# A change to a kernel

A Trainium2 kernel in raw Bass. Each change is traced through the code before it is run; then its result is given, and at the end why.

## The inputs

From the reference program:

~~~python
kernel_name = 'mk_dlrm_tower_d1_rec_r8_f8fbd5'
~~~

The reference program's inputs, by name, type and shape:

~~~text
r_dense_x: float32 [512, 128]
ids: int32 [512, 26]
tbl_0: float32 [1000, 128]
tbl_1: float32 [1250, 128]
tbl_2: float32 [12500, 128]
tbl_3: float32 [125000, 128]
tbl_4: float32 [1250, 128]
tbl_5: float32 [1000, 128]
tbl_6: float32 [1250, 128]
tbl_7: float32 [1250, 128]
tbl_8: float32 [1000, 128]
tbl_9: float32 [12500, 128]
tbl_10: float32 [1250, 128]
tbl_11: float32 [12500, 128]
tbl_12: float32 [1000, 128]
tbl_13: float32 [12500, 128]
tbl_14: float32 [12500, 128]
tbl_15: float32 [1000, 128]
tbl_16: float32 [12500, 128]
tbl_17: float32 [12500, 128]
tbl_18: float32 [12500, 128]
tbl_19: float32 [1000, 128]
tbl_20: float32 [1250, 128]
tbl_21: float32 [1000, 128]
tbl_22: float32 [1250, 128]
tbl_23: float32 [1250, 128]
tbl_24: float32 [1000, 128]
tbl_25: float32 [1250, 128]
W_top1: float32 [479, 512]
b_top1: float32 [512]
W_top2: float32 [512, 256]
b_top2: float32 [256]
W_top3: float32 [256, 1]
~~~

## The kernel

This version passes the check below. Lines that stand in the diff are not repeated here, as marked.

~~~python
from contextlib import ExitStack
import concourse.bass as bass
from concourse import mybir
F32 = mybir.dt.float32
F32R = mybir.dt.float32r
I32 = mybir.dt.int32
ALU = mybir.AluOpType
ACT = mybir.ActivationFunctionType
P = 128
B, D = 512, 128
FIELDS = 26
VECS = FIELDS + 1
QUAD = 32
TILES = B // P
PICKED = [0, 5, 8, 12, 15, 19, 21, 24]
# ... lines 16 to 52 stand in the diff
        def sb(name, shape, dt=F32):
            return ctx.enter_context(nc.sbuf_tensor(name, shape, dt))
        def pb(name, shape):
            return ctx.enter_context(nc.psum_tensor(name, shape, F32))
# ... lines 57 to 201 stand in the diff
                        pool.indirect_dma_start(
                            rows[:, t % 2, p - AHEAD, :], None, tables[f][:, :],
                            bass.IndirectOffsetOnAxis(ap=idx[:, t, f:f + 1], axis=0),
                        ).then_inc(s_rows[t % 2][k], 16)
        @block.scalar
        def _(act):
            def copy(dst, src):
                return act.activation(dst, src, ACT.Copy)
            def high_part(k):
                act.wait_ge(s_tbl[k], 16)
                if k >= 2:
# ... lines 213 to 431 stand in the diff
    import concourse.bacc as bacc
    from concourse.bass_utils import run_bass_kernel_spmd as run
    nc = bacc.Bacc("TRN2", target_bir_lowering=False, num_devices=1)
    arrays = {}
    def give(name, a):
        arrays[name] = np.ascontiguousarray(a)
        return nc.dram_tensor(name, a.shape, mybir.dt.from_np(arrays[name].dtype), kind="ExternalInput").ap()
    w1 = np.asarray(inputs["W_top1"])
# ... lines 440 to 455 stand in the diff
    return run(nc, [arrays], core_ids=[0]).results[0]["y"]
~~~

## The check

Each version is built for the chip and then run in the instruction-level simulator with its race detector on. The run must end, and the outputs must be finite and agree with the reference within bounds. A version can fail by a data race, a semaphore race, a deadlock, NaN or inf, wrong values, a read of memory that it has not written, or a refusal by the build. The simulator fills memory that was never written with NaN and refuses most reads of bytes that still belong to an earlier tile.

## Change 1, to the kernel above

~~~diff
--- before.py
+++ after.py
@@ -16,37 +16,33 @@
 SMALL = 1000
 ROWS_EACH = 8
 PADDED = P * ROWS_EACH
-PARTS = 2
 HALF = ROWS_EACH // 2
-BY_DVE = ROWS_EACH - 1
+QUARTERS = 4
+K = len(PICKED)
+BY_ACT = [2, 1, 2, 1, 2, 1, 2, 1]
+BY_DVE = [ROWS_EACH - n for n in BY_ACT]
+SQUARES = [sum(BY_ACT[:k]) for k in range(K + 1)]
 GATHERED = [f for f in range(FIELDS) if f not in PICKED]
-K = len(PICKED)
 ORDER = [FIELDS] + PICKED + GATHERED
 AHEAD = K + 1
-BLOCKS = [list(range(k, min(k + 4, VECS))) for k in range(AHEAD, VECS, 4)]
-NB = len(BLOCKS)
-FIRST = ([("lookup", k) for k in range(3)]
-         + [("block", 0), ("lookup", 3), ("block", 1), ("block", 2), ("lookup", 4), ("block", 3)]
-         + [("lookup", k) for k in range(5, K - 1)] + [("block", k) for k in range(4, NB)] + [("lookup", K - 1)])
+DUPS = QUAD - (VECS - 1)
+SLOTS = DUPS + VECS
+COLS = VECS - 1
 GROUP = P // QUAD
 GROUPS = P // GROUP
-STEPS = VECS // GROUP
-BARE = VECS - GROUP * STEPS
-FIRSTS = VECS - 1
-LOW = BARE - 1
-LOW_ROWS = VECS + LOW
-HOME = GROUP - 1
-COLS = VECS - 1
-SPARE = QUAD - FIRSTS
-SPARES = ([(q, FIRSTS, range(STEPS)) for q in range(HOME)]
-          + [(HOME, FIRSTS, range(LOW, STEPS)), (HOME, LOW_ROWS, range(LOW))])
-XROWS = sum((QUAD - r) * len(js) for _, r, js in SPARES)
-FILL = 16
-FILLS = GROUPS // FILL
+STEPS = 5
+MAIN = VECS - GROUP * STEPS
+LOW_STEPS = 3
+LOWS = [(3, 1), (2, 1 + LOW_STEPS)]
+BLOCKS = [[9, 10], [11, 12, 13, 14], [15, 16, 17, 18], [19, 20, 21, 22], [23, 24, 25, 26]]
+NB = len(BLOCKS)
+TP = 3
+FIRST = ([("lookup", 0), ("lookup", 1), ("block", 0), ("block", 1), ("lookup", 2), ("block", 2), ("lookup", 3),
+          ("block", 3), ("lookup", 4), ("block", 4)] + [("lookup", k) for k in range(5, K)])
+BEFORE = 2
 WARM = 10
-TP = 3
 N1, N2 = 512, 256
-C1, C2 = N1 // P, N2 // P
+C1 = N1 // P
 def build(nc, x_t, ids, picked_ids, picked_tables, tables, w1, b1, w2, b2, w3, out):
     ids_v = ids.rearrange("(p t) f -> p t f", t=TILES)
     with ExitStack() as ctx:
@@ -57,145 +53,139 @@
         def sem(name):
             return ctx.enter_context(nc.semaphore(name))
         row_no = sb("row_no", [P, ROWS_EACH])
-        last_row = sb("last_row", [P, 1])
+        neg_row = sb("neg_row", [P, ROWS_EACH])
+        ids_i = sb("ids_i", [K, B], I32)
+        ids_r = sb("ids_r", [K, B], F32R)
+        pick = sb("pick", [K, K, P], F32R)
         off = sb("off", [P, 2, B])
-        ids_all = sb("ids_all", [P, K, B], I32)
         tbl = sb("tbl", [P, K, ROWS_EACH, D])
         hot = sb("hot", [P, 2, ROWS_EACH, B], F32R)
-        part = sb("part", [P, 2, PARTS, ROWS_EACH, D], F32R)
-        found = sb("found", [D, AHEAD, B])
+        part = sb("part", [P, 2, 2, ROWS_EACH, D], F32R)
         ident = sb("ident", [P, P])
         idx = sb("idx", [P, TILES, FIELDS], I32)
         rows = sb("rows", [P, 2, VECS - AHEAD, D])
-        xt = sb("xt", [D, P, QUAD])
-        zt = sb("zt", [P, STEPS, P])
-        w1_sb = sb("w1_sb", [P, STEPS, N1])
+        xs = sb("xs", [D, B])
+        xt = sb("xt", [D, B, SLOTS])
+        zt = sb("zt", [P, TILES, STEPS, P])
+        w1_sb = sb("w1_sb", [P, STEPS + 1, N1])
         w2_sb = sb("w2_sb", [P, C1, N2])
-        w3_sb = sb("w3_sb", [P, C2])
+        w3_sb = sb("w3_sb", [P, N2])
         b1_sb = sb("b1_sb", [P, C1])
-        b2_sb = sb("b2_sb", [P, C2])
+        b2_sb = sb("b2_sb", [1, N2])
+        ones = sb("ones", [1, P])
         h1 = sb("h1", [P, C1, P])
-        h2 = sb("h2", [P, C2, P])
+        h2 = sb("h2", [P, N2])
         y_sb = sb("y_sb", [P, TILES])
         tp = pb("tp", [P, TP, 4, P])
-        gram = pb("gram", [P, FILLS, 4 * P])
+        gram = pb("gram", [P, GROUPS, QUAD])
         hid = pb("hid", [P, 2, 4, P])
-        ps2 = pb("ps2", [P, 4, P])
+        ps2 = pb("ps2", [P, B])
+        def dve_ids(k):
+            half = GROUPS // 2
+            return gram[:, half * (k % 2):half * (k % 2 + 1), :].rearrange("p g v -> p (g v)")
         def lookup_bank(k):
-            return hid[:, (k + K) % 2, :, :].rearrange("d a b -> d (a b)")
+            return hid[:, k % 2, :, :].rearrange("d a b -> d (a b)")
         def chunk(c):
             return hid[:, c % 2, c // 2, :]
-        def sample_grams(s, rows, f):
-            return gram[QUAD * s:QUAD * s + rows, f, 0:FILL * COLS].rearrange("p (g v) -> p g v", v=COLS)
-        s_pool = sem("pool_cleared")
+        s_no = sem("row_no_ready")
         s_zero = sem("ident_zeroed")
         s_ident = sem("ident_ready")
-        s_no = sem("row_no_ready")
-        s_pad = sem("pads_zeroed")
-        s_ids = [sem(f"picked_ids_in_{k}") for k in range(K)]
+        s_pick = sem("pick_ready")
+        s_ones = sem("ones_ready")
+        s_picked = sem("picked_ids_in")
+        s_ids = sem("picked_ids_converted")
+        s_spread_v = sem("ids_spread_for_dve")
+        s_spread_a = sem("ids_spread_for_act")
         s_tbl = [sem(f"picked_table_in_{k}") for k in range(K)]
         s_hot = sem("one_hot_ready")
         s_off = sem("distance_ready")
-        s_last = sem("last_one_hot_ready")
+        s_last = sem("last_one_hots_ready")
         s_hi = sem("high_part_ready")
         s_lo = sem("low_part_ready")
         s_look = sem("looked_up")
         s_found = sem("found_copied")
         s_idx = sem("idx_in")
         s_dense = sem("dense_in")
-        s_spare = sem("spare_rows_in")
+        s_dense_xt = sem("dense_in_xt")
         s_rows = [[sem(f"rows_in_{i}_{k}") for k in range(NB)] for i in range(2)]
         s_w1 = sem("w1_in")
         s_w2 = sem("w2_in")
         s_small = sem("w3_and_biases_in")
-        s_tr = [sem(f"transposed_{k}") for k in range(NB)]
+        s_pool = sem("pool_passed")
         s_warm = sem("warmed_up")
-        s_xt = sem("xt_blocks_ready")
-        s_xp = sem("xt_picked_ready")
+        s_tr = [sem(f"transposed_in_bank_{i}") for i in range(TP)]
+        s_xt = [sem(f"bank_{i}_in_xt") for i in range(TP)]
         s_gram = sem("gram_ready")
-        s_low_a = sem("low_pairs_copied_act")
-        s_low_v = sem("low_pairs_copied_dve")
+        s_main_a = sem("main_rows_copied_act")
+        s_main_v = sem("main_rows_copied_dve")
         s_za = sem("z_copied_act")
         s_zv = sem("z_copied_dve")
         s_l1 = sem("layer1_ready")
         s_h1 = sem("h1_ready")
         s_l2 = sem("layer2_ready")
-        s_h2 = sem("h2_ready")
-        s_l3 = sem("layer3_ready")
         s_y = sem("y_ready")
         s_out = sem("out_written")
         block = ctx.enter_context(nc.Block())
         gathers = [16 * len(blk) for blk in BLOCKS]
+        def place(t, k):
+            n = NB * t + k
+            return n % TP, n // TP + 1
         def xt_block(eng, copy, t, k):
             blk = BLOCKS[k]
-            eng.wait_ge(s_tr[k], t + 1)
-            copy(xt[:, :, blk[0]:blk[-1] + 1], tp[:, k % TP, 0:len(blk), :].rearrange("d f b -> d b f")
-                 ).then_inc(s_xt, 1)
-        def z_copies(eng, copy, t, f, samples, low_done, done):
-            eng.wait_ge(s_gram, FILLS * t + (f + 1))
-            b0, b1 = GROUP * FILL * f, GROUP * FILL * (f + 1)
-            for s in samples:
-                last = copy(
-                    zt[QUAD * HOME:QUAD * HOME + LOW_ROWS, 0:LOW, b0 + s:b1:GROUP].rearrange("p j g -> p g j"),
-                    sample_grams(s, LOW_ROWS, f)[:, :, 0:LOW])
-            last.then_inc(low_done, 1)
+            i, n = place(t, k)
+            eng.wait_ge(s_tr[i], n)
+            copy(xt[:, P * t:P * (t + 1), DUPS + blk[0]:DUPS + blk[-1] + 1],
+                 tp[:, i, 0:len(blk), :].rearrange("d f b -> d b f")).then_inc(s_xt[i], 1)
+        def z_copies(eng, copy, t, samples, main_done, done):
+            eng.wait_ge(s_gram, t + 1)
             for q in range(GROUP):
-                if q == HOME:
-                    eng.wait_ge(low_done, FILLS * t + (f + 1))
                 for s in samples:
                     last = copy(
-                        zt[QUAD * q:QUAD * q + FIRSTS, :, b0 + s:b1:GROUP].rearrange("p j g -> p g j"),
-                        sample_grams(s, FIRSTS, f)[:, :, BARE - 1 + q:COLS:GROUP])
+                        zt[QUAD * q:QUAD * (q + 1), t, :, QUAD * s:QUAD * (s + 1)],
+                        gram[QUAD * s:QUAD * (s + 1), :, MAIN - 1 + q:COLS:GROUP].rearrange("p g j -> p j g"))
+            last.then_inc(main_done, 1)
+            eng.wait_ge(main_done, t + 1)
+            for q, v in LOWS:
+                for s in samples:
+                    last = copy(
+                        zt[QUAD * q:QUAD * q + DUPS, t, 0:LOW_STEPS, QUAD * s:QUAD * (s + 1)],
+                        gram[QUAD * s:QUAD * s + DUPS, :, v - 1:v - 1 + LOW_STEPS].rearrange("p g j -> p j g"))
             last.then_inc(done, 1)
-        def picked_id_loads(eng, k):
-            eng.dma_start(ids_all[:, k, :],
-                          picked_ids[k:k + 1, :].to_broadcast([P, B])).then_inc(s_ids[k], 16)
-        def picked_table_loads(eng, k):
-            eng.dma_start(tbl[:, k],
-                          picked_tables[k].rearrange("(p c) d -> p c d", c=ROWS_EACH)).then_inc(s_tbl[k], 16)
-        def spare_rows(eng, t):
-            n = 0
-            for q, r, js in SPARES:
-                m = (QUAD - r) * len(js)
-                eng.dma_start(zt[QUAD * q + r:QUAD * (q + 1), js[0]:js[-1] + 1, :],
-                              x_t[n:n + m, t, :].rearrange("(i j) b -> i j b", j=len(js))).then_inc(s_spare, 16)
-                n += m
         @block.sync
         def _(sp):
+            def table_load(k):
+                sp.dma_start(tbl[:, k], picked_tables[k].rearrange("(p c) d -> p c d", c=ROWS_EACH)
+                             ).then_inc(s_tbl[k], 16)
             sp.dma_start(idx[:, :, :], ids_v).then_inc(s_idx, 16)
-            picked_table_loads(sp, 0)
-            for k in range(1, K):
-                picked_id_loads(sp, k)
-                picked_table_loads(sp, k)
-            sp.dma_start(found[:, 0, :], x_t[0:D].rearrange("d t b -> d (t b)")).then_inc(s_dense, 16)
-            for to, small in ((w3_sb, w3), (b1_sb, b1), (b2_sb, b2)):
+            for k in range(3):
+                table_load(k)
+            sp.dma_start(xs[:, :], x_t).then_inc(s_dense, 16)
+            for k in range(3, K):
+                table_load(k)
+            for to, small in ((w3_sb, w3.to_broadcast([P, N2])), (b1_sb, b1), (b2_sb, b2)):
                 sp.dma_start(to[:, :], small).then_inc(s_small, 16)
-            for t in range(1, TILES):
-                if t == 1:
-                    spare_rows(sp, 0)
-                    for j in range(STEPS):
-                        sp.dma_start(w1_sb[:, j, :], w1[:, j, :]).then_inc(s_w1, 16)
-                    sp.dma_start(w2_sb[:, :, :], w2.rearrange("(c p) n -> p c n", p=P)).then_inc(s_w2, 16)
-                sp.wait_ge(s_l1, C1 * t)
-                spare_rows(sp, t)
-            sp.wait_ge(s_y, TILES + 1)
+            for j in range(STEPS + 1):
+                sp.dma_start(w1_sb[:, j, :], w1[:, j, :]).then_inc(s_w1, 16)
+            sp.dma_start(w2_sb[:, :, :], w2.rearrange("(c p) n -> p c n", p=P)).then_inc(s_w2, 16)
+            sp.wait_ge(s_y, TILES)
             sp.dma_start(out.rearrange("(p t) o -> p (t o)", t=TILES), y_sb[:, :]).then_inc(s_out, 16)
             sp.wait_ge(s_out, 16)
         @block.gpsimd
         def _(pool):
-            pool.iota(row_no[:, :], [[1, ROWS_EACH]], base=0, channel_multiplier=ROWS_EACH,
-                      allow_small_or_imprecise_dtypes=True).then_inc(s_no, 1)
-            pool.iota(last_row[:, :], [[1, 1]], base=1 - ROWS_EACH, channel_multiplier=-ROWS_EACH,
-                      allow_small_or_imprecise_dtypes=True).then_inc(s_no, 1)
             pool.memset(ident[:, :], 0.0).then_inc(s_zero, 1)
             pool.wait_ge(s_zero, 1)
             pool.affine_select(out=ident[:, :], in_=ident[:, :], compare_op=ALU.not_equal, fill=1.0,
                                base=0, pattern=[[-1, P]], channel_multiplier=1).then_inc(s_ident, 1)
+            pool.iota(row_no[:, :], [[1, ROWS_EACH]], base=0, channel_multiplier=ROWS_EACH,
+                      allow_small_or_imprecise_dtypes=True).then_inc(s_no, 1)
+            pool.iota(neg_row[:, :], [[-1, ROWS_EACH]], base=0, channel_multiplier=-ROWS_EACH,
+                      allow_small_or_imprecise_dtypes=True).then_inc(s_no, 1)
             pool.wait_ge(s_idx, 16)
             for t in range(TILES):
                 for k, blk in enumerate(BLOCKS):
                     if t >= 2:
-                        pool.wait_ge(s_tr[k], t - 1)
+                        i, n = place(t - 2, k)
+                        pool.wait_ge(s_tr[i], n)
                         pool.sem_inc(s_pool, 1)
                     for p in blk:
                         f = ORDER[p]
@@ -213,219 +203,221 @@
                     act.wait_ge(s_look, k - 1)
                 for half in (slice(0, HALF), slice(HALF, ROWS_EACH)):
                     copy(part[:, k % 2, 0, half], tbl[:, k, half]).then_inc(s_hi, 1)
-            def last_one_hot(k):
-                act.wait_ge(s_ids[k], 16)
-                act.activation(off[:, k % 2, :], ids_all[:, k, :], ACT.Square,
-                               bias=last_row[:, :]).then_inc(s_off, 1)
-                act.wait_ge(s_off, k + 1)
+            def last_one_hots(k):
+                act.wait_ge(s_spread_a, k + 1)
                 if k >= 2:
                     act.wait_ge(s_look, k - 1)
-                act.activation(hot[:, k % 2, BY_DVE, :], off[:, k % 2, :], ACT.Relu,
-                               bias=1.0, scale=-1.0).then_inc(s_last, 1)
-            picked_id_loads(act, 0)
+                for n, c in enumerate(range(BY_DVE[k], ROWS_EACH)):
+                    act.activation(off[:, n, :], ps2[:, :], ACT.Square, bias=neg_row[:, c:c + 1]).then_inc(s_off, 1)
+                for n, c in enumerate(range(BY_DVE[k], ROWS_EACH)):
+                    act.wait_ge(s_off, SQUARES[k] + n + 1)
+                    made = act.activation(hot[:, k % 2, c, :], off[:, n, :], ACT.Relu, bias=1.0, scale=-1.0)
+                made.then_inc(s_last, 1)
+            def found(k):
+                act.wait_ge(s_look, k + 1)
+                v = k + 1
+                if v < DUPS:
+                    copy(xt[:, :, v], lookup_bank(k))
+                copy(xt[:, :, DUPS + v], lookup_bank(k)).then_inc(s_found, 1)
+            def dense():
+                act.wait_ge(s_dense, 16)
+                copy(xt[:, :, 0], xs[:, :])
+                copy(xt[:, :, DUPS], xs[:, :]).then_inc(s_dense_xt, 1)
+            act.dma_start(ids_i[:, :], picked_ids).then_inc(s_picked, 16)
+            act.wait_ge(s_picked, 16)
+            copy(ids_r[:, :], ids_i[:, :]).then_inc(s_ids, 1)
             act.wait_ge(s_no, 2)
-            act.sem_inc(s_h1, 1)
-            act.sem_inc(s_y, 1)
-            for k in range(2):
-                last_one_hot(k)
-                high_part(k)
+            last_one_hots(0)
+            high_part(0)
+            high_part(1)
+            last_one_hots(1)
             for what, k in FIRST:
                 if what == "block":
                     xt_block(act, copy, 0, k)
                     continue
-                act.wait_ge(s_look, k + 1)
-                if k == K - 1:
-                    copy(xt[:, :, K], lookup_bank(k)[:, 0:P]).then_inc(s_xp, 1)
-                copy(found[:, k + 1, :], lookup_bank(k)).then_inc(s_found, 1)
-                if k == K - 2:
-                    act.wait_ge(s_found, K - 1)
-                    act.wait_ge(s_dense, 16)
-                    copy(xt[:, :, VECS:LOW_ROWS].rearrange("d b k -> d k b"), found[:, 0:LOW, 0:P])
-                    copy(xt[:, :, 0:K].rearrange("d b k -> d k b"), found[:, 0:K, 0:P])
+                found(k)
                 if k + 2 < K:
                     high_part(k + 2)
-                    last_one_hot(k + 2)
-            act.wait_ge(s_found, K)
+                    last_one_hots(k + 2)
+                if k == 4:
+                    dense()
             act.wait_ge(s_small, 48)
-            def ahead(t):
-                copy(xt[:, :, VECS:LOW_ROWS].rearrange("d b k -> d k b"), found[:, 0:LOW, bass.ds(t * P, P)])
-                copy(xt[:, :, 0:AHEAD].rearrange("d b k -> d k b"),
-                     found[:, :, bass.ds(t * P, P)]).then_inc(s_xp, 1)
-            def z_fills(t):
-                for f in range(FILLS):
-                    z_copies(act, copy, t, f, (0, 1), s_low_a, s_za)
-            def hidden(t):
+            for t in range(TILES):
+                z_copies(act, copy, t, (0, 1), s_main_a, s_za)
+                if t + 1 < TILES:
+                    xt_block(act, copy, t + 1, 0)
                 for c in range(C1):
                     act.wait_ge(s_l1, C1 * t + (c + 1))
                     act.activation(h1[:, c, :], chunk(c), ACT.Relu, bias=b1_sb[:, c:c + 1]).then_inc(s_h1, 1)
-                act.wait_ge(s_l2, t + 1)
-                for c in range(C2):
-                    act.activation(h2[:, c, :], ps2[:, c, :], ACT.Relu, bias=b2_sb[:, c:c + 1]).then_inc(s_h2, 1)
-            def results(t):
-                act.wait_ge(s_l3, t + 1)
-                copy(y_sb[:, bass.ds(t, 1)], ps2[:, C2, 0:1]).then_inc(s_y, 1)
-            z_fills(0)
-            with act.Fori(0, TILES - 1) as t:
-                ahead(t + 1)
-                hidden(t)
-                z_fills(t + 1)
-                results(t)
-            hidden(TILES - 1)
-            results(TILES - 1)
+                if t + 1 < TILES:
+                    xt_block(act, copy, t + 1, 2)
+                    xt_block(act, copy, t + 1, 4)
         @block.vector
         def _(dve):
-            dve.memset(xt[:, :, LOW_ROWS:QUAD], 0.0).then_inc(s_pad, 1)
-            dve.wait_ge(s_no, 1)
-            def one_hot(k):
-                dve.wait_ge(s_ids[k], 16)
+            dve.memset(ones[:, :], 1.0).then_inc(s_ones, 1)
+            dve.wait_ge(s_ident, 1)
+            dve.tensor_copy(pick[:, :, :], ident[0:K, 0:K].rearrange("a (b o) -> a b o", o=1).to_broadcast([K, K, P])
+                            ).then_inc(s_pick, 1)
+            dve.wait_ge(s_no, 2)
+            def low_quarter(k, n):
+                here = slice(n * ROWS_EACH // QUARTERS, (n + 1) * ROWS_EACH // QUARTERS)
+                dve.wait_ge(s_hi, 2 * k + 1 + n // 2)
+                dve.tensor_tensor(part[:, k % 2, 1, here], tbl[:, k, here], part[:, k % 2, 0, here],
+                                  ALU.subtract).then_inc(s_lo, 1)
+            def table(k):
+                dve.wait_ge(s_spread_v, k + 1)
                 if k >= 2:
                     dve.wait_ge(s_look, k - 1)
-                for c in range(BY_DVE):
-                    made = dve.tensor_scalar(hot[:, k % 2, c, :], ids_all[:, k, :],
-                                             row_no[:, c:c + 1], None, ALU.is_equal)
-                    if c in (HALF - 1, BY_DVE - 1):
+                n = 0
+                for c in range(BY_DVE[k]):
+                    made = dve.tensor_scalar(hot[:, k % 2, c, :], dve_ids(k), row_no[:, c:c + 1], None, ALU.is_equal)
+                    if c in (HALF - 1, BY_DVE[k] - 1):
                         made.then_inc(s_hot, 1)
-            def low_part(k):
-                dve.wait_ge(s_hi, 2 * k + 2)
-                dve.tensor_tensor(part[:, k % 2, 1], tbl[:, k], part[:, k % 2, 0],
-                                  ALU.subtract).then_inc(s_lo, 1)
-            def z_fills(t):
-                for f in range(FILLS):
-                    z_copies(dve, dve.tensor_copy, t, f, (2, 3), s_low_v, s_zv)
-            def tile(t):
-                dve.wait_ge(s_gram, FILLS * t)
-                for k in range(NB):
-                    xt_block(dve, dve.tensor_copy, t, k)
-                dve.wait_ge(s_l1, C1 * t)
-                z_fills(t)
+                    if c >= HALF:
+                        low_quarter(k, n)
+                        n += 1
+                while n < QUARTERS:
+                    low_quarter(k, n)
+                    n += 1
             for k in range(K):
-                one_hot(k)
-                low_part(k)
-            z_fills(0)
-            with dve.Fori(1, TILES) as t:
-                tile(t)
+                table(k)
+            dve.wait_ge(s_small, 48)
+            for t in range(TILES):
+                z_copies(dve, dve.tensor_copy, t, (2, 3), s_main_v, s_zv)
+                if t + 1 < TILES:
+                    xt_block(dve, dve.tensor_copy, t + 1, 1)
+                dve.wait_ge(s_l2, t + 1)
+                dve.scalar_tensor_tensor(h2[:, :], ps2[:, 0:N2], 0.0, w3_sb[:, :], ALU.max, ALU.mult,
+                                         accum_out=y_sb[:, t:t + 1]).then_inc(s_y, 1)
+                if t + 1 < TILES:
+                    xt_block(dve, dve.tensor_copy, t + 1, 3)
         @block.tensor
         def _(pe):
+            def spread_for_dve(k):
+                if k >= 2:
+                    pe.wait_ge(s_hot, 2 * (k - 1))
+                pe.matmul(dve_ids(k), pick[:, k, :], ids_r[:, :], start=True, stop=True).then_inc(s_spread_v, 1)
+            def spread_for_act(k):
+                if k >= 1:
+                    pe.wait_ge(s_off, SQUARES[k])
+                pe.matmul(ps2[:, :], pick[:, k, :], ids_r[:, :], start=True, stop=True).then_inc(s_spread_a, 1)
             def lookup(k):
                 i = k % 2
                 if k >= 2:
                     pe.wait_ge(s_found, k - 1)
-                for n in range(PARTS):
+                for n in range(2):
                     for c in range(ROWS_EACH):
                         if n == 0 and c in (0, HALF):
                             pe.wait_ge(s_hi, 2 * k + 1 + c // HALF)
                             pe.wait_ge(s_hot, 2 * k + 1 + c // HALF)
-                        if n == 0 and c == BY_DVE:
+                        if n == 0 and c == BY_DVE[k]:
                             pe.wait_ge(s_last, k + 1)
-                        if n == 1 and c == 0:
-                            pe.wait_ge(s_lo, k + 1)
+                        if n == 1 and c % (ROWS_EACH // QUARTERS) == 0:
+                            pe.wait_ge(s_lo, QUARTERS * k + 1 + c * QUARTERS // ROWS_EACH)
                         last = pe.matmul(lookup_bank(k), part[:, i, n, c, :], hot[:, i, c, :],
-                                         start=n == 0 and c == 0, stop=n == PARTS - 1 and c == ROWS_EACH - 1)
+                                         start=n == 0 and c == 0, stop=n == 1 and c == ROWS_EACH - 1)
                 last.then_inc(s_look, 1)
-            def transposes(t, k, follows):
+            def transposes(t, k):
+                i, n = place(t, k)
                 pe.wait_ge(s_rows[t % 2][k], gathers[k] * (t // 2 + 1))
-                if k >= TP:
-                    pe.wait_ge(s_xt, NB * t + (k - TP + 1))
-                elif follows:
-                    pe.wait_ge(s_xt, NB * t)
-                for i, p in enumerate(BLOCKS[k]):
-                    last = pe.transpose(tp[:, k % TP, i, :], rows[:, t % 2, p - AHEAD, :], ident[:, :])
-                last.then_inc(s_tr[k], 1)
-            def products(f):
-                for g in range(FILL):
+                if n > 1:
+                    pe.wait_ge(s_xt[i], n - 1)
+                for at, p in enumerate(BLOCKS[k]):
+                    last = pe.transpose(tp[:, i, at, :], rows[:, t % 2, p - AHEAD, :], ident[:, :])
+                last.then_inc(s_tr[i], 1)
+            def products(t):
+                for k in range(NB):
+                    i, n = place(t, k)
+                    pe.wait_ge(s_xt[i], n)
+                if t >= 1:
+                    pe.wait_ge(s_za, t)
+                    pe.wait_ge(s_zv, t)
+                for g in range(GROUPS):
                     for s in range(GROUP):
-                        b = (f * FILL + g) * GROUP + s
-                        last = pe.matmul(
-                            gram[QUAD * s:QUAD * s + LOW_ROWS, f, g * COLS:(g + 1) * COLS],
-                            xt[:, b, 0:LOW_ROWS], xt[:, b, 1:VECS], start=True, stop=True,
-                            tile_position=(0, QUAD * s))
+                        b = P * t + QUAD * s + g
+                        last = pe.matmul(gram[QUAD * s:QUAD * (s + 1), g, 0:COLS], xt[:, b, 0:QUAD],
+                                         xt[:, b, DUPS + 1:SLOTS], start=True, stop=True,
+                                         tile_position=(0, QUAD * s))
                 last.then_inc(s_gram, 1)
-            def layer1(c):
+            def layer1(t, c):
+                pe.matmul(chunk(c), w1_sb[:, STEPS, P * c:P * (c + 1)], xs[:, P * t:P * (t + 1)],
+                          start=True, stop=False)
                 for j in range(STEPS):
-                    last = pe.matmul(chunk(c), w1_sb[:, j, c * P:(c + 1) * P], zt[:, j, :],
-                                     start=j == 0, stop=j == STEPS - 1)
+                    last = pe.matmul(chunk(c), w1_sb[:, j, P * c:P * (c + 1)], zt[:, t, j, :],
+                                     start=False, stop=j == STEPS - 1)
                 last.then_inc(s_l1, 1)
             def layer2(t, j):
-                pe.wait_ge(s_h1, C1 * t + (j + 2))
-                for c in range(C2):
-                    last = pe.matmul(ps2[:, c, :], w2_sb[:, j, c * P:(c + 1) * P], h1[:, j, :],
-                                     start=j == 0 and c == 0, stop=j == C1 - 1, skip_group_check=True)
+                if j == 0:
+                    if t >= 1:
+                        pe.wait_ge(s_y, t)
+                    pe.matmul(ps2[:, 0:N2], ones[:, :], b2_sb[:, :], start=True, stop=False)
+                pe.wait_ge(s_h1, C1 * t + j + 1)
+                last = pe.matmul(ps2[:, 0:N2], h1[:, j, :], w2_sb[:, j, :], start=False, stop=j == C1 - 1)
                 if j == C1 - 1:
                     last.then_inc(s_l2, 1)
-            def layer3(t):
-                pe.wait_ge(s_h2, C2 * t + C2)
-                for c in range(C2):
-                    last = pe.matmul(ps2[:, C2, 0:1], h2[:, c, :], w3_sb[:, c:c + 1],
-                                     start=c == 0, stop=c == C2 - 1)
-                last.then_inc(s_l3, 1)
-            def open_products(t):
-                pe.wait_ge(s_xt, NB * t + NB)
-                pe.wait_ge(s_xp, t + 1)
-                for f in range(FILLS):
-                    products(f)
-            def layers(t, following):
-                steps = iter(following)
-                for _ in range(TP):
-                    next(steps, None)
-                pe.wait_ge(s_spare, 16 * len(SPARES) * t + 16 * len(SPARES))
-                for done in (s_za, s_zv):
-                    pe.wait_ge(done, FILLS * t + FILLS)
-                layer1(0)
-                layer1(1)
-                pe.wait_ge(s_y, t + 1)
-                for j in range(2, C1):
-                    layer2(t, j - 2)
-                    layer1(j)
-                    next(steps, None)
+            pe.wait_ge(s_ident, 1)
+            for n in range(WARM):
+                last = pe.matmul(hid[:, 0, n % 4, :], ident[:, :], ident[:, :], start=True, stop=True)
+            last.then_inc(s_warm, 1)
+            pe.wait_ge(s_warm, 1)
+            pe.wait_ge(s_pick, 1)
+            pe.wait_ge(s_ids, 1)
+            spread_for_dve(0)
+            spread_for_act(0)
+            spread_for_dve(1)
+            for what, k in FIRST:
+                if what == "block":
+                    transposes(0, k)
+                    continue
+                if k + 1 < K:
+                    spread_for_act(k + 1)
+                lookup(k)
+                if k + 2 < K:
+                    spread_for_dve(k + 2)
+            pe.wait_ge(s_found, K)
+            pe.wait_ge(s_dense_xt, 1)
+            for t in range(TILES):
+                products(t)
+                if t + 1 < TILES:
+                    for k in range(BEFORE):
+                        transposes(t + 1, k)
+                if t == 0:
+                    pe.wait_ge(s_ones, 1)
+                    pe.wait_ge(s_w1, 16 * (STEPS + 1))
+                    pe.wait_ge(s_w2, 16)
+                    pe.wait_ge(s_small, 48)
+                pe.wait_ge(s_za, t + 1)
+                pe.wait_ge(s_zv, t + 1)
+                layer1(t, 0)
+                layer1(t, 1)
+                for c in range(2, C1):
+                    layer2(t, c - 2)
+                    layer1(t, c)
                 layer2(t, C1 - 2)
                 layer2(t, C1 - 1)
-                for _ in steps:
-                    pass
-            pe.wait_ge(s_ident, 1)
-            for n in range(WARM):
-                last = pe.matmul(ps2[:, n % 4, :], ident[:, :], ident[:, :], start=True, stop=True)
-            last.then_inc(s_warm, 1)
-            for what, k in FIRST:
-                if what == "lookup":
-                    lookup(k)
-                else:
-                    transposes(0, k, False)
-            pe.wait_ge(s_pad, 1)
-            pe.wait_ge(s_warm, 1)
-            pe.wait_ge(s_found, K - 1)
-            open_products(0)
-            pe.wait_ge(s_found, K)
-            pe.wait_ge(s_w1, 16 * STEPS)
-            pe.wait_ge(s_w2, 16)
-            pe.wait_ge(s_small, 48)
-            for t in range(TILES - 1):
-                layers(t, (transposes(t + 1, k, True) for k in range(NB)))
-                open_products(t + 1)
-                layer3(t)
-            layers(TILES - 1, ())
-            layer3(TILES - 1)
-def pair_rows():
+                if t + 1 < TILES:
+                    for k in range(BEFORE, NB):
+                        transposes(t + 1, k)
+def weight_rows():
     row = {}
     for i in range(VECS):
         for j in range(i + 1, VECS):
             row[i, j] = len(row)
     pairs = len(row)
-    out = [[pairs + D] * STEPS for _ in range(P)]
+    out = [[pairs + D] * (STEPS + 1) for _ in range(P)]
     def pair(a, b):
         return row[min(ORDER[a], ORDER[b]), max(ORDER[a], ORDER[b])]
     for q in range(GROUP):
         for j in range(STEPS):
-            for r in range(min(FIRSTS, BARE + GROUP * j + q)):
-                out[QUAD * q + r][j] = pair(r, BARE + GROUP * j + q)
-    for j in range(LOW):
-        for i in range(j + 1):
-            out[QUAD * HOME + VECS + i][j] = pair(i, j + 1)
-    n = 0
-    for q, r0, js in SPARES:
-        for r in range(r0, QUAD):
-            for j in js:
-                out[QUAD * q + r][j] = pairs + min(n, D)
-                n += 1
+            v = MAIN + GROUP * j + q
+            for r in range(min(v, VECS - 1)):
+                out[QUAD * q + DUPS + r][j] = pair(r, v)
+    for q, first in LOWS:
+        for j in range(LOW_STEPS):
+            for r in range(first + j):
+                out[QUAD * q + r][j] = pair(r, first + j)
+    for d in range(D):
+        out[d][STEPS] = pairs + d
     return out
 def kernel(**inputs):
     import numpy as np
@@ -440,16 +432,16 @@
     padded = np.concatenate([w1, np.zeros((1, N1), w1.dtype)])
     ids, x = np.asarray(inputs["ids"]), np.asarray(inputs["r_dense_x"])
     args = [
-        give("x_t", np.concatenate([x, np.zeros((B, XROWS - D), x.dtype)], 1).reshape(P, TILES, XROWS).transpose(2, 1, 0)),
+        give("x_t", x.reshape(P, TILES, D).transpose(2, 1, 0).reshape(D, B)),
         give("ids", ids),
         give("picked_ids", ids.reshape(P, TILES, FIELDS)[:, :, PICKED].transpose(2, 1, 0).reshape(K, B)),
         give("picked_tables", np.stack([np.pad(np.asarray(inputs[f"tbl_{f}"]), ((0, PADDED - SMALL), (0, 0))) for f in PICKED])),
         {f: give(f"tbl_{f}", inputs[f"tbl_{f}"]) for f in GATHERED},
-        give("w1", padded[np.array(pair_rows())]),
+        give("w1", padded[np.array(weight_rows())]),
         give("b1", np.asarray(inputs["b_top1"]).reshape(C1, P).T),
         give("w2", inputs["W_top2"]),
-        give("b2", np.asarray(inputs["b_top2"]).reshape(C2, P).T),
-        give("w3", np.asarray(inputs["W_top3"]).reshape(C2, P).T),
+        give("b2", np.asarray(inputs["b_top2"]).reshape(1, N2)),
+        give("w3", np.asarray(inputs["W_top3"]).reshape(1, N2)),
     ]
     out = nc.dram_tensor("y", (B, 1), F32, kind="ExternalOutput").ap()
     build(nc, *args, out)
~~~

### Trace

1. The diff, hunk by hunk.
- Constants: `DUPS`, `SLOTS`, `STEPS = 5`, `MAIN`, `LOWS`, per-lookup `BY_ACT`/`BY_DVE`/`SQUARES`, explicit `BLOCKS` and `FIRST`.
- Buffers: `ids_all`, `found` and `last_row` go. `neg_row`, `ids_i`, `ids_r`, `pick`, `xs`, `ones` come. `xt` becomes `[D, B, SLOTS]`, `zt` holds all tiles, and `w3_sb`/`b2_sb` hold rows of 256.
- PSUM: `gram` is `[P, 32, 32]`, `ps2` is `[P, 512]`, and `hid` and `tp` keep their shapes.
- Semaphores: spread, per-bank `s_tr`/`s_xt`, and main-row ones.
- Helpers: `place`, `xt_block` and `z_copies` change. The spare rows go.
- Sync: loads of `xs`, tables, small weights, and six `w1` pieces.
- GpSimd: `neg_row` iota, gather wait through `place`.
- Scalar: id conversion, one or two one-hots per lookup, copies into `xt`, unrolled tiles.
- Vector: `pick`, quarter subtractions, fused last layer.
- Tensor: id-spreading matmuls, bank-based transposes, new layers 1 and 2.
- Host: `weight_rows` and new input layouts.

2. Derived sizes. `VECS` = 27, `K` = 8, `AHEAD` = 9. `DUPS` = 32 - 26 = 6 and `SLOTS` = 6 + 27 = 33. `COLS` = 26, `GROUPS` = 32, `MAIN` = 27 - 20 = 7. `BY_ACT` sums to 12.

3. Does SBUF hold the new set? All tensors are opened through `ctx.enter_context` in one `ExitStack`, so they live together. Bytes per partition:
- `row_no` 32, `neg_row` 32: 64.
- `ids_i` 2048, `ids_r` 2048: 4160.
- `pick` 8·128·4 = 4096: 8256.
- `off` 2·512·4 = 4096: 12352.
- `tbl` 8·8·128·4 = 32768: 45120.
- `hot` 2·8·512·4 = 32768: 77888.
- `part` 2·2·8·128·4 = 16384: 94272.
- `ident` 512: 94784. `idx` 4·26·4 = 416: 95200.
- `rows` 2·18·128·4 = 18432: 113632.
- `xs` 2048: 115680.
- `xt` 512·33·4 = 67584: 183264.
- `zt` 4·5·128·4 = 10240: 193504.
- `w1_sb` 6·512·4 = 12288: 205792.
- `w2_sb` 4·256·4 = 4096: 209888.
- `w3_sb` 1024: 210912. `b1_sb` 16: 210928. `b2_sb` 1024: 211952.
- `ones` 512: 212464. `h1` 2048: 214512. `h2` 1024: 215536. `y_sb` 16: 215552.

4. The limit. The Trainium skill's SBUF page gives 224 KiB active per partition on trn2, less 16 KiB for the DMA descriptor scratch, about 208 KiB: 229376 - 16384 = 212992 bytes. The total of 215552 is 2560 bytes over.

5. The sum again, in 4-byte elements, as a check: 16 + 1024 + 1024 + 1024 + 8192 + 8192 + 4096 + 128 + 104 + 4608 + 512 + 16896 + 2560 + 3072 + 1024 + 256 + 4 + 256 + 128 + 512 + 256 + 4 = 53888, times 4 = 215552. The two sums agree.

6. Could small-partition tensors share space? `ids_i`, `ids_r` and `pick` have 8 partitions, and `b2_sb` and `ones` have one. A tensor with few partitions still reserves its bytes on all 128, so the 9728 bytes of these five count in full. Could the scratch be absent? The kernel issues `pool.indirect_dma_start`, whose descriptors are built by software and live in that carveout, and `bacc.Bacc(...)` is given no argument that shrinks it. Growth against the old version comes mostly from `xt`: 16384 before, 67584 now, with 34816 given back by `ids_all` and `found`. The overrun stands.

7. PSUM: `tp` 3 banks, `gram` 32·32·4 = 4096 bytes = 2, `hid` 2, `ps2` 1. That is exactly eight. `dve_ids(k)` takes 16·32·4 = 2048 bytes, one whole bank of `gram`.

8. Can the start-up order stall? The tensor queue runs `spread_for_dve(0)`, `spread_for_act(0)`, `spread_for_dve(1)`, then `spread_for_act(1)`, which needs `s_off` ≥ `SQUARES[1]` = 2. `last_one_hots(0)` gives two squares after `s_spread_a` ≥ 1. For k = 3 the scalar queue, after `found(1)`, waits `s_spread_a` ≥ 4. The tensor queue reaches it past blocks 0 and 1, whose `place` gives n = 1 and no wait on `s_xt`. Block 3 takes bank 0, n = 2, and waits `s_xt[0]` ≥ 1, which scalar block 0 supplies. Nothing circular appears.

9. Is `ps2` overwritten while squares still read it? `spread_for_act(k)` waits `SQUARES[k]`, all squares of earlier lookups. In layer 2, tile 0 starts after `s_found` ≥ 8, later than every square; tile 1 waits `s_y` ≥ 1. The `hid` reuse closes similarly: `layer1(t, 2)` follows `layer2(t, 0)`, which waits for chunk 0's activation.

10. Is `gram` safe between tiles? `products(1)` waits `s_za` ≥ 1 and `s_zv` ≥ 1. Within a tile the scalar copies read partitions 0 to 63 and the vector copies 64 to 127, different quadrants. The low rows overwrite rows 0 to 5 of blocks 3 and 2 after `eng.wait_ge(main_done, t + 1)`.

11. Pairs: main rows cover every r < v for v = 7 to 26 through row `DUPS + r`, and the lows cover v = 1 to 3 and 4 to 6. For r up to 25 the row is at most 31. `xt[:, b, 0:QUAD]` holds vectors 0 to 5 and then 0 to 25. All pairs appear once; other rows take the zero weight row. Duplicate slots are written by `found` for v < 6 and by `dense`.

12. Weighing. Orders, banks and pair weights close on paper. The allocation does not: 215552 bytes are asked against 212992, on every schedule and before anything runs. The remaining doubt is whether the builder's exact limit matches 208 KiB. The forecast is that the build refuses the kernel for lack of SBUF space.

Verdict before the run: the build refuses it (chance of passing: 13 in 100).

### Result

The version was refused by the build.

~~~text
AssertionError: ran out of SBUF while allocating tensor h1 (dt.float32[128, 4, 128]); need 2048B, have 352B (base=228992, top=229344)
  line 447, in kernel: build(nc, *args, out)
  line 76, in build: h1 = sb("h1", [P, C1, P])
  line 50, in sb: return ctx.enter_context(nc.sbuf_tensor(name, shape, dt))
~~~

## Trying a fix

Steps 3 to 6 found this overrun. The build stops at `h1`: 2048B needed, 352B left. With 1024 for `h2` and 16 for `y_sb`, at least 2736 bytes must go. The four-tile `zt` can become two slots, saving 5120 bytes and keeping every lookup buffer.

~~~diff
--- before.py
+++ after.py
@@ -67,5 +67,5 @@
         xs = sb("xs", [D, B])
         xt = sb("xt", [D, B, SLOTS])
-        zt = sb("zt", [P, TILES, STEPS, P])
+        zt = sb("zt", [P, 2, STEPS, P])
         w1_sb = sb("w1_sb", [P, STEPS + 1, N1])
         w2_sb = sb("w2_sb", [P, C1, N2])
@@ -142,5 +142,5 @@
                 for s in samples:
                     last = copy(
-                        zt[QUAD * q:QUAD * (q + 1), t, :, QUAD * s:QUAD * (s + 1)],
+                        zt[QUAD * q:QUAD * (q + 1), t % 2, :, QUAD * s:QUAD * (s + 1)],
                         gram[QUAD * s:QUAD * (s + 1), :, MAIN - 1 + q:COLS:GROUP].rearrange("p g j -> p j g"))
             last.then_inc(main_done, 1)
@@ -149,5 +149,5 @@
                 for s in samples:
                     last = copy(
-                        zt[QUAD * q:QUAD * q + DUPS, t, 0:LOW_STEPS, QUAD * s:QUAD * (s + 1)],
+                        zt[QUAD * q:QUAD * q + DUPS, t % 2, 0:LOW_STEPS, QUAD * s:QUAD * (s + 1)],
                         gram[QUAD * s:QUAD * s + DUPS, :, v - 1:v - 1 + LOW_STEPS].rearrange("p g j -> p j g"))
             last.then_inc(done, 1)
@@ -344,5 +344,5 @@
                           start=True, stop=False)
                 for j in range(STEPS):
-                    last = pe.matmul(chunk(c), w1_sb[:, j, P * c:P * (c + 1)], zt[:, t, j, :],
+                    last = pe.matmul(chunk(c), w1_sb[:, j, P * c:P * (c + 1)], zt[:, t % 2, j, :],
                                      start=False, stop=j == STEPS - 1)
                 last.then_inc(s_l1, 1)
~~~

The total falls from 215552 to 210432 bytes, below 212992 with room for padding. Reuse of a `zt` slot is ordered already: before writing tile t + 2, the scalar queue has waited on `s_l1` for every chunk of tile t, and the vector queue on `s_l2`, which follows those chunks through `s_h1`. No semaphore count changes. The main risk is a fault elsewhere in the large change that the allocation failure hid. Chance of passing: 82 in 100.

The patched version failed with a data race.

~~~text
RaceCondition: Single-core race (core 0)
WRITE(off) without proper synchronization with prior op READ(off) which is Activation instruction #5, but this WRITE is only synchronized with Activation instructions through #4.
Prior Instruction I-331 : ACT Activation wait:S[distance_ready]>=1 out=[dt.float32r@hot_set+3072:[[8192, 128], [1, 512]]] in=[dt.float32@off_set:[[1024, 128], [1, 512]], 1, -1, 0] func=ActivationFunctionType.Relu 
Current Instruction I-341 : ACT Activation wait:S[ids_spread_for_act]>=2 out=[dt.float32@off_set:[[1024, 128], [1, 512]]] in=[dt.float32@ps2_set:[[512, 128], [1, 512]], dt.float32@neg_row_set+7:[[8, 128], [1, 1]], 1, 0] func=ActivationFunctionType.Square  update:S[distance_ready]++1
~~~

### A second try, on top of the first

The build now allocates, so the first fault is gone and a race it hid shows. The message pairs the `Relu` I-331, which reads `off[:, 0]` for lookup 0, with the `Square` I-341, which rewrites that slot for lookup 1. Both are on the scalar queue, and the write is ordered only through Activation instruction #4, while the read is #5. The change made the slot `n` instead of `k % 2`, so every lookup reuses slot 0. The `Square` waits on `s_spread_a`, and `spread_for_act(1)` waits only on `s_off`, which counts squares, never the `Relu` reads after them. A repair must wait for those reads. `made` raises `s_last` at the last `Relu` of each lookup, so `s_last` of at least `k` before the squares covers both slots. A larger `off` would cost the space just recovered.

~~~diff
--- before.py
+++ after.py
@@ -206,4 +206,6 @@
             def last_one_hots(k):
                 act.wait_ge(s_spread_a, k + 1)
+                if k >= 1:
+                    act.wait_ge(s_last, k)
                 if k >= 2:
                     act.wait_ge(s_look, k - 1)
~~~

The wait orders each lookup's squares after all `Relu` reads of the lookup before, for slots 0 and 1. It cannot stall: `s_last` reaches `k` through instructions earlier in the same queue, whose own waits are unchanged. Other same-queue reuse, of `h2`, `h1`, `part`, `hot` and `zt`, is ordered through `s_y`, `s_h1`, `s_look`, `s_l1` and `s_l2`. No space is added. A further hidden fault or a value error in the rewritten layers remains possible. Chance of passing: 82 in 100.

The patched version passed the check.

The run confirms that the kernel fits with two `zt` slots and that the wait on `s_last` cures the race on `off`; the `zt` edits ran alone in the first try, and the patched version was not run on a chip. The second try says that the waits of the earlier instructions are unchanged. In fact each lookup after the first gains the new wait, and nothing stalls because that chain ends at lookup 0, which has no such wait. It gives up two of the four `zt` tiles. Each later lookup's first `Square` now waits for all earlier `Relu` reads, those of the other slot included. The printed code shows no other place to mend.

## Why change 1 failed

Every `sb(...)` tensor lives until the one `ExitStack` closes, so the builder's limit applies to their sum. The SBUF page of the Trainium skill gives that limit as 224 KiB less 16 KiB of DMA descriptor scratch. Before the change `xt` took 16384 bytes instead of 67584, which outweighed `ids_all` and `found`.

The second fault falls under the checker's rule on reuse: a write over bytes that an earlier instruction reads has to be ordered after that read completes, also when both stand on the scalar queue. The old kernel alternated `off[:, k % 2, :]`, and `high_part(k)` waited for `s_look` of at least `k - 1` before `last_one_hot(k)` wrote it. That lookup had itself waited for `s_last`, so the read two lookups back was done. Slot 0 is now used by every lookup, so there the read to be covered is one lookup back, which the wait on `s_look` does not reach. Slot 1 is used only by every second lookup, and its last read is still covered by that wait.

On a chip. The build refuses this version, so no program exists and nothing reaches a chip.

The trace in hindsight. The decisive steps were 3 to 5, the byte sum set against the limit, with step 6 closing the ways out; recounted, the sum holds. The result settles the doubt in step 12 over the exact limit. The declared tensors before `h1` take 212464 bytes while base=228992, so 16528 bytes are in use beyond them: the 16384 of scratch and 144 more. Top=229344 less those leaves 212816, slightly below the 212992 used.

One place was left out: steps 8 to 10 never ask whether the squares of lookup k may overwrite `off[:, n, :]` while the `Relu` activations of lookup k - 1 still read it. Step 9 asks this only of `ps2` and `hid`. The run of the first try showed that race once the build allocated, so the change held two faults, and the refusal hid the second. The patched version adds `act.wait_ge(s_last, k)` there. No step rested on left-out lines.

To carry over. When a raw kernel turns a per-tile buffer into one for the whole batch, add up every live SBUF tensor in bytes per partition, small-partition ones included, against 224 KiB less the 16 KiB descriptor scratch. If a buffer is then cut to fewer slots, or its slot index changes, check that each rewrite is ordered after the last read of the slot, directly or through other waits, a read by the same engine included.
